# Finer interleaving of the expert FFN steps: the hidden-layer helper as a staged generator, and the weight hi/lo split issued in two parts within the expert loop

A Trainium2 kernel in raw Bass, reviewed for correctness before it was run.

## The reference

~~~python
import numpy as np
import jax
import jax.numpy as jnp
def _softmax(x, axis=-1):
    return jax.nn.softmax(x, axis=axis)
def _gelu(x):
    return jax.nn.gelu(x, approximate=True)
def _silu(x):
    return jax.nn.silu(x)
def _sigmoid(x):
    return jax.nn.sigmoid(x)
def _layernorm(x, axis=-1, eps=1e-05):
    m = jnp.mean(x, axis=axis, keepdims=True)
    v = jnp.var(x, axis=axis, keepdims=True)
    return (x - m) / jnp.sqrt(v + eps)
def _scatter_add(tgt, idx, src, axis=0):
    return tgt.at[idx].add(src)
def _segment_sum(src, seg, n):
    return jax.ops.segment_sum(src, seg, n)
kernel_name = 'mk_seq_postln_d1_jaxref_r8_b75b42'
def setup_inputs(seed: int=0):
    np.random.seed(seed)
    _w = jnp.asarray
    def _L0_attn_setup():
        import jax, jax.numpy as jnp
        import numpy as np
        H = 8
        R = 2
        D = 128
        DEG = 2
        GATE_OFFSET = 6.906768
        def _power_attention(q, k, v, log_g):
            B, T, hq, d = q.shape
            scale = 1.0 / d ** 0.5
            k = jnp.repeat(k, R, axis=2)
            v = jnp.repeat(v, R, axis=2)
            logG = jnp.cumsum(log_g, axis=1)
            logG = jnp.repeat(logG, R, axis=2)
            logG = jnp.transpose(logG, (0, 2, 1))
            qk = jnp.einsum('bthd,bshd->bhts', q, k) * scale
            a = qk ** DEG
            gate = logG[:, :, :, None] - logG[:, :, None, :]
            causal = jnp.tril(jnp.ones((T, T), dtype=bool))
            a = jnp.where(causal, a * jnp.exp(gate), 0.0)
            norm = jnp.sum(a, axis=-1) + 1e-06
            y = jnp.einsum('bhts,bshd->bthd', a, v)
            y = y / jnp.transpose(norm, (0, 2, 1))[..., None]
            return y
        key = jax.random.key(seed)
        ks = jax.random.split(key, 7)
        B, T, C = (1, 256, 256)
        q_dim = H * R * D
        kv_dim = H * D
        s = 0.02
        return {'hidden_states': jax.random.normal(ks[0], (B, T, C), dtype=jnp.float32), 'Wq': jax.random.normal(ks[1], (C, q_dim), dtype=jnp.float32) * s, 'Wk': jax.random.normal(ks[2], (C, kv_dim), dtype=jnp.float32) * s, 'Wv': jax.random.normal(ks[3], (C, kv_dim), dtype=jnp.float32) * s, 'Wg': jax.random.normal(ks[4], (C, H), dtype=jnp.float32) * s, 'Wc': jax.random.normal(ks[5], (q_dim, C), dtype=jnp.float32) * s, 'bc': jnp.zeros((C,), dtype=jnp.float32)}
    _L0_attn_in = _L0_attn_setup()
    def _L0_ffn_setup():
        import jax, jax.numpy as jnp
        import numpy as np
        TOP_K = 6
        CAP_FACTOR = 2
        def _shared_swiglu(x, wg, wu, wd):
            return jax.nn.silu(x @ wg.T) * (x @ wu.T) @ wd.T
        key = jax.random.key(seed)
        ks = jax.random.split(key, 8)
        B, S, D, E, F, FS = (4, 256, 256, 64, 176, 352)
        scale = jnp.float32(0.02)
        return {'hidden_states': jax.random.normal(ks[0], (B, S, D), jnp.float32), 'gate_w': jax.random.normal(ks[1], (E, D), jnp.float32) * scale, 'w_gate': jax.random.normal(ks[2], (E, F, D), jnp.float32) * scale, 'w_up': jax.random.normal(ks[3], (E, F, D), jnp.float32) * scale, 'w_down': jax.random.normal(ks[4], (E, D, F), jnp.float32) * scale, 'sh_gate': jax.random.normal(ks[5], (FS, D), jnp.float32) * scale, 'sh_up': jax.random.normal(ks[6], (FS, D), jnp.float32) * scale, 'sh_down': jax.random.normal(ks[7], (D, FS), jnp.float32) * scale}
    _L0_ffn_in = _L0_ffn_setup()
    _d = {'L0_attn_hidden_states': _L0_attn_in['hidden_states'], 'L0_attn_Wq': _L0_attn_in['Wq'], 'L0_attn_Wk': _L0_attn_in['Wk'], 'L0_attn_Wv': _L0_attn_in['Wv'], 'L0_attn_Wg': _L0_attn_in['Wg'], 'L0_attn_Wc': _L0_attn_in['Wc'], 'L0_attn_bc': _L0_attn_in['bc'], 'L0_ffn_gate_w': _L0_ffn_in['gate_w'], 'L0_ffn_w_gate': _L0_ffn_in['w_gate'], 'L0_ffn_w_up': _L0_ffn_in['w_up'], 'L0_ffn_w_down': _L0_ffn_in['w_down'], 'L0_ffn_sh_gate': _L0_ffn_in['sh_gate'], 'L0_ffn_sh_up': _L0_ffn_in['sh_up'], 'L0_ffn_sh_down': _L0_ffn_in['sh_down']}
    _x0 = _d['L0_attn_hidden_states']
    _d['L0_attn_hidden_states'] = jax.random.normal(jax.random.fold_in(jax.random.key(seed), 1), (4, 1024, 256), dtype=_x0.dtype)
    del _x0
    return _d
def reference(L0_attn_hidden_states, L0_attn_Wq, L0_attn_Wk, L0_attn_Wv, L0_attn_Wg, L0_attn_Wc, L0_attn_bc, L0_ffn_gate_w, L0_ffn_w_gate, L0_ffn_w_up, L0_ffn_w_down, L0_ffn_sh_gate, L0_ffn_sh_up, L0_ffn_sh_down):
    def _L0_attn_ref(hidden_states, Wq, Wk, Wv, Wg, Wc, bc):
        import jax, jax.numpy as jnp
        import numpy as np
        H = 8
        R = 2
        D = 128
        DEG = 2
        GATE_OFFSET = 6.906768
        def _power_attention(q, k, v, log_g):
            B, T, hq, d = q.shape
            scale = 1.0 / d ** 0.5
            k = jnp.repeat(k, R, axis=2)
            v = jnp.repeat(v, R, axis=2)
            logG = jnp.cumsum(log_g, axis=1)
            logG = jnp.repeat(logG, R, axis=2)
            logG = jnp.transpose(logG, (0, 2, 1))
            qk = jnp.einsum('bthd,bshd->bhts', q, k) * scale
            a = qk ** DEG
            gate = logG[:, :, :, None] - logG[:, :, None, :]
            causal = jnp.tril(jnp.ones((T, T), dtype=bool))
            a = jnp.where(causal, a * jnp.exp(gate), 0.0)
            norm = jnp.sum(a, axis=-1) + 1e-06
            y = jnp.einsum('bhts,bshd->bthd', a, v)
            y = y / jnp.transpose(norm, (0, 2, 1))[..., None]
            return y
        B, T, C = hidden_states.shape
        q = (hidden_states @ Wq).reshape(B, T, H * R, D)
        k = (hidden_states @ Wk).reshape(B, T, H, D)
        v = (hidden_states @ Wv).reshape(B, T, H, D)
        g = hidden_states @ Wg
        log_g = jax.nn.log_sigmoid(GATE_OFFSET + g.astype(jnp.float32))
        y = _power_attention(q, k, v, log_g)
        y = y.reshape(B, T, H * R * D)
        return y @ Wc + bc
    def _L0_ffn_ref(hidden_states, gate_w, w_gate, w_up, w_down, sh_gate, sh_up, sh_down):
        import jax, jax.numpy as jnp
        import numpy as np
        TOP_K = 6
        CAP_FACTOR = 2
        def _shared_swiglu(x, wg, wu, wd):
            return jax.nn.silu(x @ wg.T) * (x @ wu.T) @ wd.T
        B, S, D = hidden_states.shape
        E = gate_w.shape[0]
        x = hidden_states.reshape(-1, D)
        N = x.shape[0]
        A = N * TOP_K
        C = CAP_FACTOR * ((A + E - 1) // E)
        scores = jax.nn.softmax(x @ gate_w.T, axis=-1)
        topk_w, topk_idx = jax.lax.top_k(scores, TOP_K)
        topk_w = topk_w / (topk_w.sum(-1, keepdims=True) + 1e-20)
        flat_e = topk_idx.reshape(-1)
        flat_w = topk_w.reshape(-1)
        order = jnp.argsort(flat_e)
        se = flat_e[order]
        st = order // TOP_K
        sw = flat_w[order]
        counts = jnp.bincount(flat_e, length=E)
        offsets = jnp.cumsum(counts) - counts
        pos = jnp.arange(A) - offsets[se]
        valid = pos < C
        pos_c = jnp.minimum(pos, C - 1)
        buf = jnp.zeros((E, C, D), x.dtype).at[se, pos_c].add(jnp.where(valid[:, None], x[st], jnp.zeros((), x.dtype)))
        g = jnp.einsum('ecd,efd->ecf', buf, w_gate)
        u = jnp.einsum('ecd,efd->ecf', buf, w_up)
        eo = jnp.einsum('ecf,edf->ecd', jax.nn.silu(g) * u, w_down)
        gathered = eo[se, pos_c] * (sw * valid.astype(sw.dtype))[:, None]
        y = jnp.zeros_like(x).at[st].add(gathered).reshape(B, S, D)
        return y + _shared_swiglu(hidden_states, sh_gate, sh_up, sh_down)
    x = L0_attn_hidden_states
    x = _layernorm(x + _L0_attn_ref(x, L0_attn_Wq, L0_attn_Wk, L0_attn_Wv, L0_attn_Wg, L0_attn_Wc, L0_attn_bc), axis=-1)
    x = _layernorm(x + _L0_ffn_ref(x, L0_ffn_gate_w, L0_ffn_w_gate, L0_ffn_w_up, L0_ffn_w_down, L0_ffn_sh_gate, L0_ffn_sh_up, L0_ffn_sh_down), axis=-1)
    return x
_drawn_inputs = setup_inputs
def setup_inputs(seed=0):
    import zlib
    import numpy as np
    out = dict(_drawn_inputs(seed))
    spreads = {'L0_attn_bc': (0.0, 0.1)}
    factors = {'L0_attn_Wg': 8.0,
     'L0_ffn_gate_w': 8.0,
     'L0_ffn_w_gate': 8.0,
     'L0_ffn_w_up': 8.0,
     'L0_ffn_w_down': 8.0,
     'L0_ffn_sh_gate': 2.896,
     'L0_ffn_sh_up': 2.859,
     'L0_ffn_sh_down': 2.858}
    for name, (base, spread) in spreads.items():
        noise = np.random.default_rng([zlib.crc32(name.encode()), seed]).standard_normal(out[name].shape)
        drawn = base * np.exp(spread * noise) if base else spread * noise
        out[name] = jnp.asarray(drawn.astype(out[name].dtype))
    for name, factor in factors.items():
        out[name] = (out[name] * factor).astype(out[name].dtype)
    return out
~~~

## The kernel before

This version passed the check below.

Parts that the change does not touch are left out, as marked.

~~~python
from contextlib import ExitStack
import math
import concourse.bass as bass
from concourse import mybir
F32 = mybir.dt.float32
F32R = mybir.dt.float32r
BF16 = mybir.dt.bfloat16
I32 = mybir.dt.int32
U32 = mybir.dt.uint32
ALU = mybir.AluOpType
ACT = mybir.ActivationFunctionType
AX = mybir.AxisListType
P = 128
B, T, C = 4, 1024, 256
H, R, D = 8, 2, 128
E, F, FS, TOPK, CAP_FACTOR = 64, 176, 352, 6, 2
N = B * T
CC = C // P
TILES = T // P
GROUP = 2 * P
NG = T // GROUP
GATE_OFFSET = 6.906768
SCALE = 1.0 / D ** 0.5
NORM_EPS = 1e-6
LN_EPS = 1e-5
TOPK_EPS = 1e-20
CAP = CAP_FACTOR * ((N * TOPK + E - 1) // E)
CT = CAP // P
VH = D + 2
VW = VH + D
NOWHERE = 1 << 20
NEG = -1e30
FB = F - P
FBO = 64
GU = 2 * P + FBO + FB
KB = FBO + FB
WEIGHTS = CC * GU + 2 * C
MAIN = 512
MT = MAIN // P
ROW = C + E + 4
TOKEN_COL = C + E
NX = E + FS // F
TOKC = 512
OQ, OK, OV, OC = 0, CC * R * D, CC * (R + 1) * D, CC * (R + 2) * D
K_ID, K_TRI, K_STRICT, K_MASK, K_BASE, K_IOTA, K_END = 0, 128, 256, 384, 640, 704, 768
class Signal:
    def __init__(self, sem, step, software_dma=False):
        self.sem, self.step, self.count, self.software_dma = sem, step, 0, software_dma
class Queue:
# ... lines 50 to 86 left out
    def run(eng, items):
        for waits, issue, tells in items:
# ... lines 89 to 91 left out
            if tells is not None:
                ins.then_inc(tells.sem, tells.step)
def f32(ap):
    return ap.bitcast(F32)
def build(nc, xT, x, wall, wg, gw, bc, wffn, table, out):
    slots = nc.dram_tensor("slots", [E * CAP, ROW], F32).ap()
    y_part = [nc.dram_tensor(f"y_part{i}", [N + CAP, C], F32).ap() for i in range(2)]
    x1_dram = nc.dram_tensor("x1_dram", [N, C], F32).ap()
    x1t_dram = nc.dram_tensor("x1t_dram", [2, P, CC, N], F32).ap()
    decay_dram = nc.dram_tensor("decay_dram", [B, H, T], F32).ap()
    with ExitStack() as ctx:
        def signal(name, step=1, software_dma=False):
            return Signal(ctx.enter_context(nc.semaphore(name)), step, software_dma)
        pe, act, dve, pool, sp = Queue(), Queue(), Queue(), Queue(), Queue()
        def sb(stack, name, shape, dt=F32):
            return stack.enter_context(nc.sbuf_tensor(name, shape, dt))
        bank = [ctx.enter_context(nc.psum_tensor(f"bank{i}", [P, 512], F32)) for i in range(8)]
# ... lines 109 to 204 left out
        with ExitStack() as att:
# ... lines 206 to 565 left out
            def turn(n, g, normalised):
# ... lines 567 to 576 left out
                def later():
                    t2 = dve.put(lambda e: e.tensor_tensor(yt_lo[:, :, :], src, f32(yt_hi[:, :, :]), ALU.subtract),
                                 mm + t, s_yt_lo)
                    misc["free"][m] = t + t2
                    ready.extend(t + t2)
                put_off.append((m, later))
                return ready
            def project(n, g, ready):
                b = n // H
# ... lines 586 to 599 left out
            def route(b):
                i = b % 2
                st = {}
                L, Q = s_ln, s_route
                def layer_norm():
                    for j in range(TILES):
                        dve.put(lambda e, j=j: e.bn_stats(stats[:, j, :], acc[i][:, j, :]), tok["acc", b], L)
                        if j % 2:
                            yield
                    t = [(L, L.count)]
                    for j in range(TILES):
                        t = dve.put(lambda e, j=j: e.bn_aggr(mv[:, j, :], stats[:, j, :]), t, L)
                    t = dve.put(lambda e: e.tensor_scalar(std[:, :], mv[:, :, 1], LN_EPS, None, ALU.add), t, L)
                    t = act.put(lambda e: e.activation(std[:, :], std[:, :], ACT.Sqrt), t, s_ln_act)
                    yield
                    t = dve.put(lambda e: e.reciprocal(rstd[:, :], std[:, :]), t, L)
                    for j in range(TILES):
                        t = dve.put(lambda e, j=j: e.tensor_scalar(rows[:, j, 0:C], acc[i][:, j, :], mv[:, j, 0:1],
                                                                   rstd[:, j:j + 1], ALU.subtract, ALU.mult),
                                    t + tok.get("rows_read", []), L)
                        if j % 2:
                            yield
                    st["x1"] = tok["ln", b] = t
                    sp.put(lambda e: e.dma_start(x1_dram[b * T:(b + 1) * T, :].rearrange("(j p) c -> p j c", p=P),
# ... lines 624 to 628 left out
                def turn_x1():
                    for k in range(NG):
                        st["pair"] = turn_x1_group(k)
                        yield
                        logit_group(k, st["pair"])
                        yield
                def turn_x1_group(k):
                    m, ps, free = take_misc()
# ... lines 637 to 643 left out
                    hi, lo = x1t_hi, x1t_lo
                    t = act.put(lambda e: e.activation(hi[:, :, :], src, ACT.Copy),
                                mm + tok.get("x1t_read", []), s_x1t_hi)
                    t2 = dve.put(lambda e: e.tensor_tensor(lo[:, :, :], src, f32(hi[:, :, :]),
                                                           ALU.subtract), mm + t, s_x1t_lo)
                    misc["free"][m] = t + t2
                    ts = slice(b * T + k * GROUP, b * T + (k + 1) * GROUP)
                    sp.put(lambda e: e.dma_start(x1t_dram[0, :, :, ts], f32(hi[:, :, :])), t, s_x1t_out)
                    stored = sp.put(lambda e: e.dma_start(x1t_dram[1, :, :, ts], f32(lo[:, :, :])), t2,
                                    s_x1t_out)
                    return t, t2, stored
                def logit_group(k, pair):
                    t, t2, stored = pair
                    hi, lo = x1t_hi, x1t_lo
                    m, ps_lg, free = take_misc()
                    lg = ps_lg[:, 0:2 * E].rearrange("p (j e) -> p j e", e=E)
                    for jj in range(2):
                        js = slice(jj * P, (jj + 1) * P)
                        mm = product(lg[:, jj, :], [(hi[:, c, js], lo[:, c, js], gw_hi[:, c, :], gw_lo[:, c, :])
                                                    for c in range(CC)],
                                     t + t2 + free + tab_ready, s_misc if jj else None, first=(jj == 0))
                    tok["x1t_read"] = stored + mm
                    t = dve.put(lambda e: e.tensor_copy(shifted[:, 2 * k:2 * k + 2, :], lg), mm, s_route)
                    misc["free"][m] = t
                    st["logit"] = t
                def logits():
# ... lines 670 to 672 left out
                    t = dve.put(lambda e: e.tensor_reduce(row_max[:, :], lg, AX.X, ALU.max), mm, Q)
                    t = dve.put(lambda e: e.tensor_tensor(shifted[:, :, :], lg, wide(row_max), ALU.subtract), t, Q)
                    t = act.put(lambda e: e.activation(shifted[:, :, :], shifted[:, :, :], ACT.Exp), t, s_route_act)
                    yield
                    t = dve.put(lambda e: e.tensor_reduce(row_sum[:, :], shifted[:, :, :], AX.X, ALU.add), t, Q)
                    t = dve.put(lambda e: e.reciprocal(row_rec[:, :], row_sum[:, :]), t, Q)
                    st["t"] = dve.put(lambda e: e.tensor_tensor(scores[:, :, :], shifted[:, :, :], wide(row_rec),
                                                                ALU.mult), t, Q)
                    yield
                def top():
                    t = st["t"]
                    for j in range(TILES):
                        dve.put(lambda e, j=j: e.max(out=top8[:, j, :], in_=scores[:, j, :]), t, Q)
                    t = [(Q, Q.count)]
                    yield
                    for j in range(TILES):
                        dve.put(lambda e, j=j: e.max_index(out=top8_at[:, j, :], in_max=top8[:, j, :],
                                                           in_values=scores[:, j, :]), t, Q)
                    t = [(Q, Q.count)]
                    yield
                    t = dve.put(lambda e: e.tensor_copy(chosen_at[:, :, :], top8_at[:, :, 0:TOPK]), t, Q)
                    q4 = TILES // 4
                    iota = tab[:, K_IOTA:K_IOTA + E].unsqueeze(1).to_broadcast([P, q4 * TOPK, E])
                    for q in range(4):
                        js = slice(q * q4, (q + 1) * q4)
                        t = dve.put(lambda e, js=js: e.tensor_tensor(
                            onehot[:, :, :], chosen_at[:, js, :].rearrange("p j k -> p (j k)").unsqueeze(2)
                            .to_broadcast([P, q4 * TOPK, E]), iota, ALU.is_equal), t, Q)
                        yield
                        t = dve.put(lambda e, js=js: e.tensor_reduce(
                            chosen[:, js, :], onehot[:, :, :].rearrange("p (j k) e -> p j e k", k=TOPK), AX.X,
                            ALU.add), t, Q)
                        yield
                    st["t"] = dve.put(lambda e: e.tensor_copy(chosen_bf[:, :, :], chosen[:, :, :]), t, Q)
                def count():
# ... lines 708 to 726 left out
                    misc["free"][m] = [(Q, Q.count)]
                    yield
                    t = dve.put(lambda e: e.tensor_scalar(over[:, :, :], slot_of[:, :, :], float(CAP), float(NOWHERE),
                                                          ALU.is_ge, ALU.mult), t, Q)
                    t = dve.put(lambda e: e.tensor_tensor(
                        slot_of[:, :, :], slot_of[:, :, :],
# ... lines 733 to 735 left out
                def slot_numbers():
# ... lines 737 to 739 left out
                    for q in range(4):
                        js = slice(q * q4, (q + 1) * q4)
                        t = dve.put(lambda e, js=js: e.tensor_tensor(
                            onehot[:, :, :], chosen_at[:, js, :].rearrange("p j k -> p (j k)").unsqueeze(2)
                            .to_broadcast([P, q4 * TOPK, E]), iota, ALU.is_equal), t, Q)
                        yield
                        for jj in range(q4):
                            t2 = dve.put(lambda e, j=q * q4 + jj, jj=jj: e.tensor_tensor(
                                onehot[:, jj * TOPK:(jj + 1) * TOPK, :], onehot[:, jj * TOPK:(jj + 1) * TOPK, :],
                                slot_of[:, j:j + 1, :].to_broadcast([P, TOPK, E]), ALU.mult), t, Q)
                        t = dve.put(lambda e, js=js: e.tensor_reduce(
                            slot_f[:, js, :].rearrange("p j k -> p (j k)"), onehot[:, :, :], AX.X, ALU.add), t2, Q)
                        yield
                    st["slot"] = dve.put(lambda e: e.tensor_copy(slot_u[:, :, :], slot_f[:, :, :]),
                                         t + tok.get("rows_read", []), Q)
                    t = dve.put(lambda e: e.tensor_tensor(scores[:, :, :], scores[:, :, :], chosen[:, :, :], ALU.mult),
                                (), Q)
                    t = dve.put(lambda e: e.tensor_reduce(top_sum[:, :], scores[:, :, :], AX.X, ALU.add), t, Q)
                    t = dve.put(lambda e: e.tensor_scalar(top_sum[:, :], top_sum[:, :], TOPK_EPS, None, ALU.add), t, Q)
                    t = dve.put(lambda e: e.reciprocal(top_rec[:, :], top_sum[:, :]), t, Q)
                    st["w"] = dve.put(lambda e: e.tensor_tensor(
                        rows[:, :, C:C + E], scores[:, :, :], top_rec[:, :].unsqueeze(2).to_broadcast([P, TILES, E]),
                        ALU.mult), t + tok.get("rows_read", []), Q)
                def scatter(j):
                    for k in range(TOPK):
# ... lines 765 to 770 left out
                for stage in (layer_norm, turn_x1, logits, top, count, slot_numbers):
                    yield from stage()
                    yield
                for j in range(TILES):
                    scatter(j)
                    yield
            AHEAD = 3
            UNITS = len(units) // (B * H)
            MUST_AT, BACKGROUND_AT = (0, 2, 5, 8, 10, 11, 12, 14, 15, 16), range(1, UNITS)
            GATE_STEPS = 5
            ARGS_AT = {4: 2, 12: 3, 15: NG, 18: NG + 1}
            PREPARE_AT = 17
            LOAD_AT = {8: 0, 13: 1, 16: 2, 19: 3}
            LATE = ((3, 2), (2, 2), (2, 6), (2, 2))
            prepare_batch(0)
            load_qkv_weights(0)
            load_out_weights(0)
            for step in gates(0):
                pass
            for k in range(2):
                load_decay(0, k)
# ... lines 792 to 813 left out
            for u, (n, g, s) in enumerate(units):
# ... lines 815 to 818 left out
                if s == 0:
                    if g == 0:
                        for part in {H - 2: (H - 2, H - 1)}.get(n, (n,)) if n < H - 1 else ():
                            fill_dram(part)
                        if n + 1 < B * H:
                            if (n + 1) % H == 0:
                                gate_steps = gates((n + 1) // H)
                                must += [lambda: next(gate_steps)] * GATE_STEPS
                            must += qkv_tasks(n + 1)
                if u + AHEAD < len(units):
# ... lines 829 to 848 left out
                elif at in BACKGROUND_AT:
                    next(background, None)
                if (g, s) == (1, 1):
                    assert not [x_ for x_ in late if x_[2] < n]
# ... lines 853 to 856 left out
                    if n % H == 0 and n:
                        assert next(background, None) is None
                        background = route(n // H - 1)
                if at == PREPARE_AT and (n + 2) % H == 0 and n + 2 < B * H:
# ... lines 861 to 868 left out
            catch_up()
            assert next(background, None) is None
            last_route = route(B - 1)
            att_done = (tok["proj", B * H - 1] + [(s, s.count) for s in (
                s_acc, s_yt_hi, s_a_hi, s_a_lo, s_y, s_w_split, s_wc_split, s_mask_act, s_num, s_off, s_av, s_acc0,
                s_gate_act, s_gate_dve, s_qkv_lo, s_slots0, s_decay_out)])
        with ExitStack() as ffn:
            WS, XS, YS, HS = 4, 5, 3, 4
            w_raw_f = [sb(ffn, f"w_raw_f{i}", [P, WEIGHTS]) for i in range(2)]
            wf_hi = [sb(ffn, f"wf_hi{i}", [P, WEIGHTS], F32R) for i in range(WS)]
            wf_lo = [sb(ffn, f"wf_lo{i}", [P, WEIGHTS], F32R) for i in range(WS)]
            gate_up_w = lambda a: a[:, 0:CC * GU].rearrange("p (c f) -> p c f", c=CC)
            down_w = lambda a: a[:, CC * GU:].rearrange("p (k m) -> p k m", k=2)
            xr = [sb(ffn, f"xr{i}", [P, MT, ROW]) for i in range(XS)]
            xe_hi = [sb(ffn, f"xe_hi{i}", [P, CC, MAIN], F32R) for i in range(2)]
            xe_lo = [sb(ffn, f"xe_lo{i}", [P, CC, MAIN], F32R) for i in range(2)]
            silu_a = sb(ffn, "silu_a", [P, MAIN])
            silu_b = sb(ffn, "silu_b", [FB, MAIN])
            h_a = sb(ffn, "h_a", [P, MAIN])
            h_b = sb(ffn, "h_b", [FB, MAIN])
            ha_hi = [sb(ffn, f"ha_hi{i}", [P, MAIN], F32R) for i in range(HS)]
            ha_lo = [sb(ffn, f"ha_lo{i}", [P, MAIN], F32R) for i in range(HS)]
            hb = [sb(ffn, f"hb{i}", [KB, MAIN], F32R) for i in range(HS)]
            y_e = [sb(ffn, f"y_e{i}", [P, MT, C]) for i in range(YS)]
            c_raw = [signal(f"c_raw{i}", 16) for i in range(2)]
            c_zero, c_wh, c_wl = signal("c_zero"), signal("c_wh"), signal("c_wl")
            c_x = [signal(f"c_x{i}", 16) for i in range(2)]
            c_r = [signal(f"c_r{i}", 16) for i in range(XS)]
            c_xh, c_xl, c_t = signal("c_xh"), signal("c_xl"), signal("c_t")
            c_gu, c_silu, c_h, c_hh, c_hl, c_dn, c_y = (signal(k) for k in (
                "c_gu", "c_silu", "c_h", "c_hh", "c_hl", "c_dn", "c_y"))
            c_store = signal("c_store", 16)
            c_yd, c_count = signal("c_yd"), signal("c_count")
            c_add = [signal(f"c_add{i}", 16, software_dma=True) for i in range(2)]
            zero = att_done
            for i in range(HS):
                zero = pool.put(lambda e, i=i: e.memset(f32(hb[i][:, :]), 0.0), att_done, c_zero)
            use = {}
            job = {}
            slot_w = lambda x_id: x_id % WS if x_id < E else WS - 2 + x_id - E
            def weights_load(x_id):
                i = job["raw", x_id] = use["raw_n"] = (use.get("raw_n", -1) + 1) % 2
                job["raw_in", x_id] = sp.put(lambda e: e.dma_start(w_raw_f[i][:, :], wffn[x_id]),
                                             att_done + use.get(("raw", i), []), c_raw[i])
            def weights_split(x_id):
                i, w = job["raw", x_id], slot_w(x_id)
                free = use.get(("w_read", w), []) + att_done
                t = act.put(lambda e: e.activation(wf_hi[w][:, :], w_raw_f[i][:, :], ACT.Copy),
                            job["raw_in", x_id] + free, c_wh)
                use["raw", i] = use["w", w] = dve.put(lambda e: e.tensor_tensor(
                    wf_lo[w][:, :], w_raw_f[i][:, :], f32(wf_hi[w][:, :]), ALU.subtract), t + free, c_wl)
            gu_free = [[], []]
            def gate_up(k, w, x_hi, x_lo, width, ready):
                b0 = 3 * (k % 2)
                g_hi, g_lo = gate_up_w(wf_hi[w]), gate_up_w(wf_lo[w])
                mms = []
                for n, cols in enumerate((slice(0, P), slice(P, 2 * P), slice(2 * P, GU))):
                    m = cols.stop - cols.start
                    mms.append(product(bank[b0 + n][0:m, 0:width], [(g_hi[:, c, cols], g_lo[:, c, cols], x_hi[:, c, :],
                                                                     x_lo[:, c, :]) for c in range(CC)],
                                       ready + use["w", w] + gu_free[k % 2], c_gu))
                return mms
            def hidden_a(k, width, mms):
                b0, i = 3 * (k % 2), k % HS
                free = use.get(("h", i), [])
                ga, ua = bank[b0][:, 0:width], bank[b0 + 1][:, 0:width]
                s, h = silu_a[:, 0:width], h_a[:, 0:width]
                t = act.put(lambda e: e.activation(s, ga, ACT.Silu), mms[0] + use.get("silu_a_read", []), c_silu)
                d = dve.put(lambda e: e.tensor_tensor(h, ua, s, ALU.mult), mms[1] + t + use.get("h_a_read", []), c_h)
                use["silu_a_read"] = d
                t2 = act.put(lambda e: e.activation(ha_hi[i][:, 0:width], h, ACT.Copy), d + free, c_hh)
                l = dve.put(lambda e: e.tensor_tensor(ha_lo[i][:, 0:width], h, f32(ha_hi[i][:, 0:width]), ALU.subtract),
                            t2 + d + free, c_hl)
                use["h_a_read"] = l
                gu_free[k % 2] = t + d
            def hidden_b(k, width, mms):
                b0, i = 3 * (k % 2), k % HS
                free = use.get(("h", i), []) + zero
                gb, ub = bank[b0 + 2][0:FB, 0:width], bank[b0 + 2][FBO:KB, 0:width]
                s, h = silu_b[:, 0:width], h_b[:, 0:width]
                t = act.put(lambda e: e.activation(s, gb, ACT.Silu), mms[2] + use.get("silu_b_read", []), c_silu)
                d = dve.put(lambda e: e.tensor_tensor(h, ub, s, ALU.mult), t + use.get("h_b_read", []), c_h)
                use["silu_b_read"] = d
                t2 = act.put(lambda e: e.activation(hb[i][0:FB, 0:width], h, ACT.Copy), d + free, c_hh)
                l = dve.put(lambda e: e.tensor_tensor(hb[i][FBO:KB, 0:width], h, f32(hb[i][0:FB, 0:width]), ALU.subtract),
                            t2 + d + free, c_hl)
                use["h_b_read"] = l
                gu_free[k % 2] = gu_free[k % 2] + t + d
                job["h", k] = t2 + l
            def down(steps, t0, dst, needs, first):
                mms = []
                for k, w in steps:
                    i, ts = k % HS, slice(t0, t0 + P)
                    d_hi, d_lo = down_w(wf_hi[w]), down_w(wf_lo[w])
                    mms += [(ha_hi[i][:, ts], d_hi[:, 0, :]), (ha_hi[i][:, ts], d_lo[:, 0, :]),
                            (ha_lo[i][:, ts], d_hi[:, 0, :]),
                            (hb[i][:, ts], d_hi[0:KB, 1, :]), (hb[i][:, ts], d_lo[0:KB, 1, :])]
                for n, (a, b_) in enumerate(mms):
                    done = pe.put(lambda e, a=a, b_=b_, n=n: e.matmul(dst, a, b_, start=(first and n == 0),
                                                                      stop=(n == len(mms) - 1), skip_group_check=True),
                                  needs if n == 0 else (), c_dn if n == len(mms) - 1 else None)
                return done
            sh = (E, E + 1)
            k = 0
            M = N // MAIN
            def shared_load(m):
                i, r = m % 2, m % XS
                ms = slice(m * MAIN, (m + 1) * MAIN)
                stores = x1_stored[m * MAIN // T]
                need = stores + use.get(("xe", i), []) + att_done
                sp.put(lambda e: e.dma_start(f32(xe_hi[i][:, :, :]), x1t_dram[0, :, :, ms]), need, c_x[i])
                job["x", m] = sp.put(lambda e: e.dma_start(f32(xe_lo[i][:, :, :]), x1t_dram[1, :, :, ms]), (), c_x[i])
                job["r", m] = sp.put(lambda e: e.dma_start(
                    xr[r][:, :, 0:C], x1_dram[ms, :].rearrange("(j p) c -> p j c", p=P)), use.get(("xr", r), []), c_r[r])
            def shared_up(m):
                nonlocal k
                i = m % 2
                job["k", m] = k
                for w in sh:
                    mms = gate_up(k, slot_w(w), xe_hi[i][:, :, :], xe_lo[i][:, :, :], MAIN, job["x", m])
                    hidden_a(k, MAIN, mms)
                    hidden_b(k, MAIN, mms)
                    k += 1
                use["xe", i] = [(c_gu, c_gu.count)]
            def shared_down(m):
                r, y, k0 = m % XS, m % YS, job["k", m]
                steps = [(k0, slot_w(sh[0])), (k0 + 1, slot_w(sh[1]))]
                for pair in range(MAIN // GROUP):
                    q, ps, free = take_misc()
                    for jj in range(2):
                        mm = down(steps, (2 * pair + jj) * P, ps[:, jj * C:(jj + 1) * C],
                                  job["h", k0] + job["h", k0 + 1] + free, jj == 0)
                    t = dve.put(lambda e, ps=ps, pair=pair: e.tensor_tensor(
                        y_e[y][:, 2 * pair:2 * pair + 2, :], ps[:, :].rearrange("p (j c) -> p j c", c=C),
                        xr[r][:, 2 * pair:2 * pair + 2, 0:C], ALU.add),
                        mm + job["r", m] + use.get(("y", y), []) + att_done, c_yd)
                    misc["free"][q] = t
                for kk, w in steps:
                    use["h", kk % HS] = mm
                    use["w_read", w] = mm
                use["xr", r] = t
                use["y", y] = use["stored"] = sp.put(lambda e: e.dma_start(y_part[0][m * MAIN:(m + 1) * MAIN, :].rearrange(
                    "(j p) c -> p j c", p=P), y_e[y][:, :, :]), t, c_store)
            def expert_load(x_id, r, first, tiles):
                s0 = x_id * CAP + first * P
                job["xr", r] = sp.put(lambda e: e.dma_start(
                    xr[r][:, 0:tiles, :], slots[s0:s0 + tiles * P, :].rearrange("(j p) c -> p j c", p=P)),
                    tok["scatter"] + use.get(("xr", r), []), c_r[r])
            def expert_turn(r, i, tiles):
                for pair in range(tiles // 2):
                    q, ps, free = take_misc()
                    for jj in range(2):
                        for c in range(CC):
                            mm = pe.put(lambda e, jj=jj, c=c, ps=ps, pair=pair: e.transpose(
                                ps[:, c * GROUP + jj * P:c * GROUP + (jj + 1) * P],
                                xr[r][:, 2 * pair + jj, c * P:(c + 1) * P], ident),
                                job["xr", r] + free, c_t if (jj, c) == (1, CC - 1) else None)
                    src = ps[:, :].rearrange("p (c t) -> p c t", c=CC)
                    ts = slice(pair * GROUP, (pair + 1) * GROUP)
                    free = use.get(("xe", i), [])
                    t = act.put(lambda e, src=src, ts=ts: e.activation(xe_hi[i][:, :, ts], src, ACT.Copy), mm + free, c_xh)
                    t2 = dve.put(lambda e, src=src, ts=ts: e.tensor_tensor(xe_lo[i][:, :, ts], src, f32(xe_hi[i][:, :, ts]),
                                                                           ALU.subtract), mm + t + free, c_xl)
                    misc["free"][q] = t + t2
                job["xe", i] = t + t2
            def expert_down(x_id, kk, r, y, tiles):
                part = x_id % 2
                for j in range(tiles):
                    q, ps, free = take_misc()
                    mm = down([(kk, slot_w(x_id))], j * P, ps[:, 0:C], job["h", kk] + free, True)
                    t = act.put(lambda e, j=j, ps=ps: e.activation(y_e[y][:, j, :], ps[:, 0:C], ACT.Copy,
                                                                   scale=xr[r][:, j, C + x_id:C + x_id + 1]),
                                mm + use.get(("y", y), []), c_y)
                    misc["free"][q] = t
                    added = pool.put(lambda e, j=j: e.indirect_dma_start(
                        out=y_part[part], out_offset=bass.IndirectOffsetOnAxis(
                            ap=xr[r][:, j, TOKEN_COL:TOKEN_COL + 1].bitcast(U32), axis=0),
                        in_=y_e[y][:, j, :], in_offset=None, bounds_check=N + CAP - 1, oob_is_err=True,
                        compute_op=ALU.add), t + use["stored"] + use.get(("added", part), []), c_add[part])
                use["h", kk % HS] = mm
                use["w_read", slot_w(x_id)] = mm
                use["added", part] = use["y", y] = use["xr", r] = added
            for x_id in sh:
                weights_load(x_id)
            shared_load(0)
            shared_load(1)
            for x_id in sh:
                weights_split(x_id)
            def route_some(count):
                for _ in range(count):
                    next(last_route, None)
            route_some(12)
            shared_up(0)
            for m in range(M):
                if m + 1 < M:
                    shared_up(m + 1)
                route_some(5)
                shared_down(m)
                route_some(4)
                if m + 2 < M:
                    shared_load(m + 2)
                if m < 2:
                    weights_load(m)
                if m in (2, 3):
                    weights_split(m - 2)
            for step in last_route:
                pass
            counted = dve.put(lambda e: e.tensor_copy(counts[:, :], taken[0:1, :]), [(s_route, s_route.count)], c_count)
            for x_id in range(2):
                expert_load(x_id, x_id % XS, 0, MT)
            weights_load(2)
            weights_split(2)
            weights_load(3)
            expert_turn(0, 0, MT)
            step = {}
            for x_id in range(E):
                if x_id + 4 < E:
                    weights_load(x_id + 4)
                if x_id + 2 < E:
                    expert_load(x_id + 2, (x_id + 2) % XS, 0, MT)
                if x_id + 1 < E:
                    expert_turn((x_id + 1) % XS, (x_id + 1) % 2, MT)
                i = x_id % 2
                step[x_id] = k
                mms = gate_up(k, slot_w(x_id), xe_hi[i][:, :, :], xe_lo[i][:, :, :], MAIN, job["xe", i])
                use["xe", i] = mms[2]
                hidden_a(k, MAIN, mms)
                if x_id:
                    expert_down(x_id - 1, k - 1, (x_id - 1) % XS, (x_id - 1) % YS, MT)
                hidden_b(k, MAIN, mms)
                k += 1
                if x_id + 3 < E:
                    weights_split(x_id + 3)
            expert_down(E - 1, k - 1, (E - 1) % XS, (E - 1) % YS, MT)
            for x_id in range(E):
                for q in (pe, act, dve, pool, sp):
                    q.begin_if()
                weights_load(x_id)
                expert_load(x_id, 0, MT, CT - MT)
                weights_split(x_id)
                expert_turn(0, 0, CT - MT)
                width = (CT - MT) * P
                mms = gate_up(k, slot_w(x_id), xe_hi[0][:, :, 0:width], xe_lo[0][:, :, 0:width], width, job["xe", 0])
                use["xe", 0] = mms[2]
                hidden_a(k, width, mms)
                hidden_b(k, width, mms)
                expert_down(x_id, k, 0, 0, CT - MT)
                k += 1
                for q in (pe, act, dve, pool, sp):
                    q.end_if(counted, lambda e, x_id=x_id: e.value_load(counts[0:1, x_id:x_id + 1], min_val=0, max_val=N) > MAIN)
            DT = 4
            part1 = [sb(ffn, f"part1_{i}", [P, DT, C]) for i in range(2)]
            d_in = [signal(f"d_in{i}", 16) for i in range(2)]
            d_sum, d_dve, d_act = signal("d_sum"), signal("d_dve"), signal("d_act")
            d_out = signal("d_out", 16)
            all_added = use["added", 0] + use["added", 1]
            for n in range(N // (DT * P)):
                i = n % 2
                y = acc[i][:, 0:DT, :]
                ns = slice(n * DT * P, (n + 1) * DT * P)
                st_, mv_, sd, rs = (stats[:, i * DT:(i + 1) * DT, :], mv[:, i * DT:(i + 1) * DT, :],
                                    std[:, i * DT:(i + 1) * DT], rstd[:, i * DT:(i + 1) * DT])
                sp.put(lambda e, ns=ns, y=y: e.dma_start(y, y_part[0][ns, :].rearrange("(j p) c -> p j c", p=P)),
                       all_added + tok["ln", B - 1] + tok["ln", B - 2] + tok.get(("out", n - 2), []), d_in[i])
                got = sp.put(lambda e, ns=ns, i=i: e.dma_start(part1[i][:, :, :], y_part[1][ns, :].rearrange(
                    "(j p) c -> p j c", p=P)), tok.get(("sum", n - 2), []), d_in[i])
                t = tok["sum", n] = pool.put(lambda e, y=y, i=i: e.tensor_tensor(y, y, part1[i][:, :, :], ALU.add), got,
                                             d_sum)
                for j in range(DT):
                    dve.put(lambda e, j=j, y=y, st_=st_: e.bn_stats(st_[:, j, :], y[:, j, :]), t, d_dve)
                t = [(d_dve, d_dve.count)]
                for j in range(DT):
                    t2 = dve.put(lambda e, j=j, st_=st_, mv_=mv_: e.bn_aggr(mv_[:, j, :], st_[:, j, :]),
                                 t + tok.get(("norm", n - 2), []), d_dve)
                t = dve.put(lambda e, mv_=mv_, sd=sd: e.tensor_scalar(sd, mv_[:, :, 1], LN_EPS, None, ALU.add), t2, d_dve)
                t = act.put(lambda e, sd=sd: e.activation(sd, sd, ACT.Sqrt), t, d_act)
                t = dve.put(lambda e, sd=sd, rs=rs: e.reciprocal(rs, sd), t, d_dve)
                for j in range(DT):
                    t2 = dve.put(lambda e, j=j, y=y, mv_=mv_, rs=rs: e.tensor_scalar(
                        y[:, j, :], y[:, j, :], mv_[:, j, 0:1], rs[:, j:j + 1], ALU.subtract, ALU.mult), t, d_dve)
                tok["norm", n] = t2
                tok["out", n] = sp.put(lambda e, ns=ns, y=y: e.dma_start(out[ns, :].rearrange(
                    "(j p) c -> p j c", p=P), y), t2, d_out)
            for s in (d_out, c_store, s_x1_out, s_x1t_out, s_decay_out, s_slots0):
                sp.items.append(([(s.sem, s.count)], lambda e: None, None))
# ... lines 1154 to 1157 left out
        block.gpsimd(lambda e: Queue.run(e, pool.items))
        block.scalar(lambda e: Queue.run(e, act.items))
        block.vector(lambda e: Queue.run(e, dve.items))
        block.tensor(lambda e: Queue.run(e, pe.items))
def constants(np):
# ... lines 1163 to 1169 left out
    t[:, K_IOTA:K_IOTA + E] = np.arange(E)
    return t
def kernel(**inputs):
    import numpy as np
# ... lines 1174 to 1187 left out
    gu = wffn[:, :, 0:CC * GU].reshape(NX, P, CC, GU)
    for o, block in ((0, gate[:, 0:P]), (P, up[:, 0:P]), (2 * P, gate[:, P:]), (2 * P + FBO, up[:, P:])):
        gu[:, :, :, o:o + block.shape[1]] = block.reshape(NX, -1, CC, P).transpose(0, 3, 2, 1)
    wffn[:, :, 0:CC * GU] = gu.reshape(NX, P, CC * GU)
    dn = np.concatenate([get("L0_ffn_w_down").transpose(0, 2, 1), get("L0_ffn_sh_down").T.reshape(FS // F, F, C)])
    wffn[:, :, CC * GU:CC * GU + C] = dn[:, 0:P]
    for o in (0, FBO):
        wffn[:, o:o + FB, CC * GU + C:] = dn[:, P:]
    arrays = {
        "xT": x.T.reshape(CC, P, N).transpose(1, 0, 2), "x": x, "wall": wall, "wg": chunks(get("L0_attn_Wg")),
# ... lines 1198 to 1201 left out
    aps = [nc.dram_tensor(k, v.shape, mybir.dt.from_np(v.dtype), kind="ExternalInput").ap() for k, v in arrays.items()]
    out = nc.dram_tensor("out_rows", (N, C), F32, kind="ExternalOutput").ap()
    build(nc, *aps, out)
    result = run(nc, [arrays], core_ids=[0])
    return result.results[0]["out_rows"].reshape(B, T, C)
~~~

## The change

The change aims to keep ScalarE and VectorE from stalling on each other in the routed-expert loop. The two hidden helpers become one generator with four stages. The weight split issues its ScalarE half at once and returns a closure for its VectorE half, so both halves can sit in the gaps between the hidden stages of the current expert. The token-row load is queued ahead of the weight load, and the shared experts and the overflow passes run the same pieces straight through.

~~~diff
--- before.py
+++ after.py
@@ -914,10 +914,12 @@
                 i, w = job["raw", x_id], slot_w(x_id)
                 free = use.get(("w_read", w), []) + att_done
                 t = act.put(lambda e: e.activation(wf_hi[w][:, :], w_raw_f[i][:, :], ACT.Copy),
                             job["raw_in", x_id] + free, c_wh)
-                use["raw", i] = use["w", w] = dve.put(lambda e: e.tensor_tensor(
-                    wf_lo[w][:, :], w_raw_f[i][:, :], f32(wf_hi[w][:, :]), ALU.subtract), t + free, c_wl)
+                def low():
+                    use["raw", i] = use["w", w] = dve.put(lambda e: e.tensor_tensor(
+                        wf_lo[w][:, :], w_raw_f[i][:, :], f32(wf_hi[w][:, :]), ALU.subtract), t + free, c_wl)
+                return low
             gu_free = [[], []]
             def gate_up(k, w, x_hi, x_lo, width, ready):
                 b0 = 3 * (k % 2)
                 g_hi, g_lo = gate_up_w(wf_hi[w]), gate_up_w(wf_lo[w])
@@ -927,35 +929,33 @@
                     mms.append(product(bank[b0 + n][0:m, 0:width], [(g_hi[:, c, cols], g_lo[:, c, cols], x_hi[:, c, :],
                                                                      x_lo[:, c, :]) for c in range(CC)],
                                        ready + use["w", w] + gu_free[k % 2], c_gu))
                 return mms
-            def hidden_a(k, width, mms):
+            def hidden(k, width, mms):
                 b0, i = 3 * (k % 2), k % HS
                 free = use.get(("h", i), [])
                 ga, ua = bank[b0][:, 0:width], bank[b0 + 1][:, 0:width]
-                s, h = silu_a[:, 0:width], h_a[:, 0:width]
-                t = act.put(lambda e: e.activation(s, ga, ACT.Silu), mms[0] + use.get("silu_a_read", []), c_silu)
-                d = dve.put(lambda e: e.tensor_tensor(h, ua, s, ALU.mult), mms[1] + t + use.get("h_a_read", []), c_h)
+                gb, ub = bank[b0 + 2][0:FB, 0:width], bank[b0 + 2][FBO:KB, 0:width]
+                sa, ha = silu_a[:, 0:width], h_a[:, 0:width]
+                sb_, hb32 = silu_b[:, 0:width], h_b[:, 0:width]
+                t = act.put(lambda e: e.activation(sa, ga, ACT.Silu), mms[0] + use.get("silu_a_read", []), c_silu)
+                yield
+                d = dve.put(lambda e: e.tensor_tensor(ha, ua, sa, ALU.mult), mms[1] + t + use.get("h_a_read", []), c_h)
                 use["silu_a_read"] = d
-                t2 = act.put(lambda e: e.activation(ha_hi[i][:, 0:width], h, ACT.Copy), d + free, c_hh)
-                l = dve.put(lambda e: e.tensor_tensor(ha_lo[i][:, 0:width], h, f32(ha_hi[i][:, 0:width]), ALU.subtract),
-                            t2 + d + free, c_hl)
-                use["h_a_read"] = l
-                gu_free[k % 2] = t + d
-            def hidden_b(k, width, mms):
-                b0, i = 3 * (k % 2), k % HS
-                free = use.get(("h", i), []) + zero
-                gb, ub = bank[b0 + 2][0:FB, 0:width], bank[b0 + 2][FBO:KB, 0:width]
-                s, h = silu_b[:, 0:width], h_b[:, 0:width]
-                t = act.put(lambda e: e.activation(s, gb, ACT.Silu), mms[2] + use.get("silu_b_read", []), c_silu)
-                d = dve.put(lambda e: e.tensor_tensor(h, ub, s, ALU.mult), t + use.get("h_b_read", []), c_h)
-                use["silu_b_read"] = d
-                t2 = act.put(lambda e: e.activation(hb[i][0:FB, 0:width], h, ACT.Copy), d + free, c_hh)
-                l = dve.put(lambda e: e.tensor_tensor(hb[i][FBO:KB, 0:width], h, f32(hb[i][0:FB, 0:width]), ALU.subtract),
-                            t2 + d + free, c_hl)
-                use["h_b_read"] = l
-                gu_free[k % 2] = gu_free[k % 2] + t + d
-                job["h", k] = t2 + l
+                t2 = act.put(lambda e: e.activation(ha_hi[i][:, 0:width], ha, ACT.Copy), d + free, c_hh)
+                yield
+                tb = act.put(lambda e: e.activation(sb_, gb, ACT.Silu), mms[2] + use.get("silu_b_read", []), c_silu)
+                db = dve.put(lambda e: e.tensor_tensor(hb32, ub, sb_, ALU.mult), tb + use.get("h_b_read", []), c_h)
+                use["silu_b_read"] = db
+                use["h_a_read"] = dve.put(lambda e: e.tensor_tensor(ha_lo[i][:, 0:width], ha, f32(ha_hi[i][:, 0:width]),
+                                                                    ALU.subtract), t2 + d + free, c_hl)
+                gu_free[k % 2] = t + d + tb + db
+                yield
+                tb2 = act.put(lambda e: e.activation(hb[i][0:FB, 0:width], hb32, ACT.Copy), db + free + zero, c_hh)
+                use["h_b_read"] = dve.put(lambda e: e.tensor_tensor(hb[i][FBO:KB, 0:width], hb32, f32(hb[i][0:FB, 0:width]),
+                                                                    ALU.subtract), tb2 + db + free, c_hl)
+                job["h", k] = tb2 + use["h_a_read"] + use["h_b_read"]
+                yield
             def down(steps, t0, dst, needs, first):
                 mms = []
                 for k, w in steps:
                     i, ts = k % HS, slice(t0, t0 + P)
@@ -985,10 +985,10 @@
                 i = m % 2
                 job["k", m] = k
                 for w in sh:
                     mms = gate_up(k, slot_w(w), xe_hi[i][:, :, :], xe_lo[i][:, :, :], MAIN, job["x", m])
-                    hidden_a(k, MAIN, mms)
-                    hidden_b(k, MAIN, mms)
+                    for step in hidden(k, MAIN, mms):
+                        pass
                     k += 1
                 use["xe", i] = [(c_gu, c_gu.count)]
             def shared_down(m):
                 r, y, k0 = m % XS, m % YS, job["k", m]
@@ -1052,9 +1052,9 @@
                 weights_load(x_id)
             shared_load(0)
             shared_load(1)
             for x_id in sh:
-                weights_split(x_id)
+                weights_split(x_id)()
             def route_some(count):
                 for _ in range(count):
                     next(last_route, None)
             route_some(12)
@@ -1069,50 +1069,55 @@
                     shared_load(m + 2)
                 if m < 2:
                     weights_load(m)
                 if m in (2, 3):
-                    weights_split(m - 2)
+                    weights_split(m - 2)()
             for step in last_route:
                 pass
             counted = dve.put(lambda e: e.tensor_copy(counts[:, :], taken[0:1, :]), [(s_route, s_route.count)], c_count)
             for x_id in range(2):
                 expert_load(x_id, x_id % XS, 0, MT)
             weights_load(2)
-            weights_split(2)
+            weights_split(2)()
             weights_load(3)
             expert_turn(0, 0, MT)
             step = {}
             for x_id in range(E):
+                if x_id + 2 < E:
+                    expert_load(x_id + 2, (x_id + 2) % XS, 0, MT)
                 if x_id + 4 < E:
                     weights_load(x_id + 4)
-                if x_id + 2 < E:
-                    expert_load(x_id + 2, (x_id + 2) % XS, 0, MT)
                 if x_id + 1 < E:
                     expert_turn((x_id + 1) % XS, (x_id + 1) % 2, MT)
                 i = x_id % 2
                 step[x_id] = k
                 mms = gate_up(k, slot_w(x_id), xe_hi[i][:, :, :], xe_lo[i][:, :, :], MAIN, job["xe", i])
                 use["xe", i] = mms[2]
-                hidden_a(k, MAIN, mms)
+                h_steps = hidden(k, MAIN, mms)
+                next(h_steps)
+                if x_id + 3 < E:
+                    split_lo = weights_split(x_id + 3)
+                next(h_steps)
+                if x_id + 3 < E:
+                    split_lo()
+                next(h_steps)
                 if x_id:
                     expert_down(x_id - 1, k - 1, (x_id - 1) % XS, (x_id - 1) % YS, MT)
-                hidden_b(k, MAIN, mms)
+                next(h_steps)
                 k += 1
-                if x_id + 3 < E:
-                    weights_split(x_id + 3)
             expert_down(E - 1, k - 1, (E - 1) % XS, (E - 1) % YS, MT)
             for x_id in range(E):
                 for q in (pe, act, dve, pool, sp):
                     q.begin_if()
                 weights_load(x_id)
                 expert_load(x_id, 0, MT, CT - MT)
-                weights_split(x_id)
+                weights_split(x_id)()
                 expert_turn(0, 0, CT - MT)
                 width = (CT - MT) * P
                 mms = gate_up(k, slot_w(x_id), xe_hi[0][:, :, 0:width], xe_lo[0][:, :, 0:width], width, job["xe", 0])
                 use["xe", 0] = mms[2]
-                hidden_a(k, width, mms)
-                hidden_b(k, width, mms)
+                for step in hidden(k, width, mms):
+                    pass
                 expert_down(x_id, k, 0, 0, CT - MT)
                 k += 1
                 for q in (pe, act, dve, pool, sp):
                     q.end_if(counted, lambda e, x_id=x_id: e.value_load(counts[0:1, x_id:x_id + 1], min_val=0, max_val=N) > MAIN)
~~~

## The check

The check is the build for the chip, then a run in the instruction-level simulator with its race detector on. The run must end, and the outputs must be finite and agree with the reference within bounds. The ways it can end:

A. it passes
B. a data race: two accesses to the same memory (SBUF, PSUM or DRAM) that nothing orders, a PSUM bank conflict among them
C. a semaphore race: a wait that different increments can meet, or an increment or clear that is not ordered with a wait and can change what the wait sees
D. deadlock or hang: instructions wait on each other for ever, whether the build finds the cycle, the simulator stops, or the run times out
E. NaN or inf turns up in an output or on the way
F. wrong values: finite, but they differ from the reference by more than the check allows
G. a read of memory that was never written or still holds another tile's data, or an access out of bounds
H. the build refuses the kernel: no space, an operand or instruction that the hardware rules do not allow, or a check of the builder such as low-precision accumulation
I. the chip stops the program with an error

## The review, before the run

**Weight slots `wf_hi[w]`, `wf_lo[w]` (riskiest).** There are `WS = 4` slots and `slot_w(x_id) = x_id % WS`. Expert `x_id + 3` therefore lands in slot `(x_id + 3) % 4 = (x_id - 1) % 4`, the slot of expert `x_id - 1`. The last reader of that slot is `down` of expert `x_id - 1`, which is queued in trip `x_id` by `expert_down(x_id - 1, ...)`. Only that call records the reader, with `use["w_read", slot_w(x_id)] = mm`.

Before the change, `weights_split(x_id + 3)` came at the end of the trip, after `expert_down`, so `free = use.get(("w_read", w), []) + att_done` picked up that matmul. Now both `split_lo = weights_split(x_id + 3)` and `split_lo()` run before `expert_down(x_id - 1, ...)`. `free` is computed at the `weights_split` call, so it holds the previous owner's token.

Trip 0 splits expert 3 into slot 3. Its `w_read` comes from the last `shared_down`, and no expert down is pending, so this trip is safe.

Trip 1 splits expert 4 into slot 0. No `expert_down` has run and the shared experts use slots 2 and 3, so `("w_read", 0)` does not exist and `free` is only `att_done`. The ScalarE copy into `wf_hi[0]` waits on `raw_in` of expert 4 and, by queue order, on `silu_a` of expert 1, which needs only `mms[0]` of gate_up(1). On TensorE, `down` of expert 0 comes after all of gate_up(1) and still reads `wf_hi[0]` and `wf_lo[0]`.

Other edges that could order the pair:
- `down` waits on `job["h", k-1]` from the previous trip and on the misc bank's `free`. With gate/up on banks 0–5, two banks appear to remain. Tiles 0 and 1 then wait on `expert_turn`'s copies, which ScalarE queues before the split. Neither tile is ordered against the write.
- Tiles 2 and 3 wait on `expert_down`'s own ScalarE copies, queued after the split. They would follow the `wf_hi` overwrite and read expert 4's weights. The VectorE write of `wf_lo` stays unordered against all four tiles.
- gate_up(x_id-1) is safe: it precedes `mms[0]` of gate_up(x_id), which `silu_a` waits for.

The same pattern recurs on trips 1 to 60. The down matmuls would mix two experts' weights, so values would also be wrong if the run went on.

**Raw buffers.** `weights_load(x_id + 4)` needs the split of `x_id + 2`, whose `low` ran one trip earlier and set `use["raw", i]`. No load falls between the two halves of a split. Safe.

**Closures.** `i, w, t, free` are local to each `weights_split` call, and `k` is a generator parameter. Four `next` calls meet four yields, and `job["h", k]` is set before the last one. Safe.

**silu, h, ha, hb.** Each `use[...]` token that `hidden` sets is set before the next generator starts, and `use["h", i]` is set by the down call before the generator four steps later reads it. `job["h", k]` omits `t2`, but `h_a_read` waited on it. The VectorE write of `hb` drops its direct wait on `zero`, but `tb2` carries it. Safe.

**PSUM.** `gu_free[k % 2] = t + d + tb + db` is set in the third stage, before gate_up two steps later reads it. Safe.

**Deadlock.** In trip order, after `expert_turn`'s copies, ScalarE issues silu_a, split-hi, ha_hi, silu_b, four y copies, hb. VectorE issues, after `expert_turn`'s subtracts, mult a, split-lo, mult b, ha_lo, hb_lo. Every wait points to an item queued earlier. The swapped SP loads wait on older trips. No cycle.

**Shapes, dtypes, numerics.** Operands are unchanged from the passing version. Reusing the name `step` in the overflow loop is harmless.

**Least trust:** `split_lo = weights_split(x_id + 3)` placed ahead of `expert_down(x_id - 1, ...)`.

Chances: A 3%, B 87%, C 1%, D 1%, E 1%, F 5%, G 1%, H 1%, I 0%.

Forecast: B

## The result

The version failed with a data race.

~~~text
RaceCondition: Single-core race (core 0)
READ(wf_hi0) without proper synchronization with prior op WRITE(wf_hi0) which is Activation instruction #2498, but this READ is only synchronized with Activation instructions through #2495.
Prior Instruction I-13051 : ACT Activation wait:S[c_raw0]>=64 out=[dt.float32r@wf_hi0_set:[[1248, 128], [1, 1248]]] in=[dt.float32@w_raw_f0_set:[[1248, 128], [1, 1248]], 0, 1, 0] func=ActivationFunctionType.Copy  update:S[c_wh]++1
Current Instruction I-45150 :  PE Matmult wait:S[c_xl]>=5 out=[dt.float32@bank6_set:[[512, 128], [1, 256]]] in=[dt.float32r@wf_hi0_set+736:[[1248, 128], [1, 256]], dt.float32r@ha_hi0_set:[[512, 128], [1, 128]]] start_tensor_calc=True stop_tensor_calc=False tile_size=(128, 128) tile_position=(0, 0) 
~~~

## The repair

A later version passed the same check. Against the failing version:

~~~diff
--- before.py
+++ after.py
@@ -1071,39 +1071,37 @@
                     weights_load(m)
                 if m in (2, 3):
                     weights_split(m - 2)()
             for step in last_route:
                 pass
             counted = dve.put(lambda e: e.tensor_copy(counts[:, :], taken[0:1, :]), [(s_route, s_route.count)], c_count)
             for x_id in range(2):
                 expert_load(x_id, x_id % XS, 0, MT)
             weights_load(2)
-            weights_split(2)()
-            weights_load(3)
             expert_turn(0, 0, MT)
             step = {}
             for x_id in range(E):
                 if x_id + 2 < E:
                     expert_load(x_id + 2, (x_id + 2) % XS, 0, MT)
-                if x_id + 4 < E:
-                    weights_load(x_id + 4)
+                if x_id + 3 < E:
+                    weights_load(x_id + 3)
                 if x_id + 1 < E:
                     expert_turn((x_id + 1) % XS, (x_id + 1) % 2, MT)
                 i = x_id % 2
                 step[x_id] = k
                 mms = gate_up(k, slot_w(x_id), xe_hi[i][:, :, :], xe_lo[i][:, :, :], MAIN, job["xe", i])
                 use["xe", i] = mms[2]
                 h_steps = hidden(k, MAIN, mms)
                 next(h_steps)
-                if x_id + 3 < E:
-                    split_lo = weights_split(x_id + 3)
+                if x_id + 2 < E:
+                    split_lo = weights_split(x_id + 2)
                 next(h_steps)
-                if x_id + 3 < E:
+                if x_id + 2 < E:
                     split_lo()
                 next(h_steps)
                 if x_id:
                     expert_down(x_id - 1, k - 1, (x_id - 1) % XS, (x_id - 1) % YS, MT)
                 next(h_steps)
                 k += 1
             expert_down(E - 1, k - 1, (E - 1) % XS, (E - 1) % YS, MT)
             for x_id in range(E):
                 for q in (pe, act, dve, pool, sp):
~~~

## Which parts matter

Each of these was run through the same check:

- only the part of the repair at lines 1087 to 1088 (from `if x_id + 4 < E:`) of the failing version: failed with a data race ("RaceCondition: Single-core race (core 0) / WRITE(w_raw_f1) without proper synchronization with prior op WRITE(w_raw_f1) that updates c_raw1 to 48, but this WRITE only waited on c_raw1 >= 32. Both are SDMA packets (numbered per (queue, engine) ring, over the whole run, in the order their producers registered them): prior is packets on HWDGE queue of SP (qSPDynamicHW) engines 0,1,2,3,4,5,6,7,8,9,10,11,12,13,14,15 (#359 on engine 0); current is packets on HWDGE queue of SP (qSPDynamicHW) engines 0,1,2,3,4,5,6,7,8,9,10,11,12,13,14,15 (#363 on engine 0): same")
- only the part of the repair at lines 1097 to 1100 (from `if x_id + 3 < E:`) of the failing version: failed with a data race ("RaceCondition: Single-core race (core 0) / WRITE(w_raw_f1) without proper synchronization with prior op WRITE(w_raw_f1) that updates c_raw1 to 48, but this WRITE only waited on c_raw1 >= 32. Both are SDMA packets (numbered per (queue, engine) ring, over the whole run, in the order their producers registered them): prior is packets on HWDGE queue of SP (qSPDynamicHW) engines 0,1,2,3,4,5,6,7,8,9,10,11,12,13,14,15 (#359 on engine 0); current is packets on HWDGE queue of SP (qSPDynamicHW) engines 0,1,2,3,4,5,6,7,8,9,10,11,12,13,14,15 (#363 on engine 0): same")
- the repair without its part at lines 1080 to 1081 (from `weights_split(2)()`) of the failing version: failed with a data race ("RaceCondition: Single-core race (core 0) / WRITE(w_raw_f1) without proper synchronization with prior op WRITE(w_raw_f1) that updates c_raw1 to 48, but this WRITE only waited on c_raw1 >= 32. Both are SDMA packets (numbered per (queue, engine) ring, over the whole run, in the order their producers registered them): prior is packets on HWDGE queue of SP (qSPDynamicHW) engines 0,1,2,3,4,5,6,7,8,9,10,11,12,13,14,15 (#359 on engine 0); current is packets on HWDGE queue of SP (qSPDynamicHW) engines 0,1,2,3,4,5,6,7,8,9,10,11,12,13,14,15 (#363 on engine 0): same")
- the repair without its part at lines 1097 to 1100 (from `if x_id + 3 < E:`) of the failing version: failed with a data race ("RaceCondition: Single-core race (core 0) / WRITE(w_raw_f0) without proper synchronization with prior op WRITE(w_raw_f0) that updates c_raw0 to 48, but this WRITE only waited on c_raw0 >= 32. Both are SDMA packets (numbered per (queue, engine) ring, over the whole run, in the order their producers registered them): prior is packets on HWDGE queue of SP (qSPDynamicHW) engines 0,1,2,3,4,5,6,7,8,9,10,11,12,13,14,15 (#358 on engine 0); current is packets on HWDGE queue of SP (qSPDynamicHW) engines 0,1,2,3,4,5,6,7,8,9,10,11,12,13,14,15 (#362 on engine 0): same")

## Why

The fault is an order of queueing in the expert loop. `split_lo = weights_split(x_id + 3)` and `split_lo()` now stand ahead of `expert_down(x_id - 1, ...)`. With `WS = 4`, expert `x_id + 3` has slot `(x_id + 3) % 4`, the same slot as expert `x_id - 1`. That expert's down matmuls are still its pending readers, and they are recorded only at the end of `expert_down`, by `use["w_read", slot_w(x_id)] = mm`. `weights_split` computes `free` when it is called, so it cannot contain them.

The message can be counted to trip 1.
- **Writer:** raw buffer 0 receives the first shared expert (`E`) and then experts 0, 2 and 4, so `c_raw0` runs 16, 32, 48, 64. The write waiting on `S[c_raw0]>=64` is expert 4's copy into slot 0.
- **Reader:** the shared experts use 16 steps, so expert 0 has k = 16 and hidden slot 0. `CC * GU` = 2 × 368 = 736, so `wf_hi0_set+736` is the down weight, and `ha_hi0_set` from offset 0 is token tile 0. The reader is the first matmul of `expert_down(0, ...)`.
- **Missing order:** `c_xl` rises by 2 per `expert_turn` (experts 0, 1, 2), so `c_xl>=5` is the freeing of a misc bank by the first pair of expert 2. On ScalarE in trip 1 the queue is: first pair copy, second pair copy, `silu_a` of expert 1, split of expert 4. The split is three places after the first pair copy, which fits #2498 against #2495. Nothing the matmul waits on reaches the split, and the split waits on nothing the matmul tells.

The split hunk of the repair removes this. Trip `x_id` now splits expert `x_id + 2` into slot `(x_id - 2) % 4`. The down of expert `x_id - 2` was queued in trip `x_id - 1`, so `free` holds its `c_dn` token. That is a real ordering and therefore a cure. It gives up one trip of split-ahead distance.

The other two hunks keep the raw buffers consistent with the new distance. Expert 2 is split in trip 0, and expert 3 is loaded in trip 0, each exactly once. That the hunks must move together shows in the partial runs:
- **Pre-loop lines kept** (the load-only, split-only and "without 1080 to 1081" runs): expert 3 is loaded before the loop into raw buffer 1, bringing `c_raw1` to 48. The load into that buffer in trip 1 comes before any split of it, so it inherits only the split of expert 1, which waited for 32. That is the message printed.
- **Split hunk left out:** expert 2 is never split. Trip 1 loads expert 4 over it in raw buffer 0 with only expert 0's split behind it, hence 48 against 32.

These messages are new faults made by half a schedule change. Each run stops at its first race, so they do not show whether the `wf_hi` race was still present. By the code, it was wherever the split stayed at `x_id + 3`. No run holds the pre-loop and split hunks without the load hunk.

The `hidden` generator and the swapped SP loads stay in the passing version, so they are not the cause. Keeping distance 3 and moving both halves of the split after `expert_down` should also work, as the older order did; not run.

## On a chip

It would do harm on a chip. The architecture page of the Trainium skill says engines run in parallel and synchronise only through semaphores, and none keeps the split behind the down matmuls, so those matmuls could read another expert's weights with no error. By the code, tiles 2 and 3 wait on ScalarE copies queued after the overwrite of `wf_hi`, so they would read the wrong weights in any timing; no chip run is shown.

## The review in hindsight

The review was right, and for the right reason. The deciding step was to reduce the slot of expert `x_id + 3` to that of `x_id - 1`, and then to notice that `free` is computed at the `weights_split` call, before `expert_down(x_id - 1, ...)` records its matmul.

It named trip 1, expert 4 and slot 0, which are the trip, expert and slot that the message's semaphore counts give. It also closed the side door correctly: "Tiles 0 and 1 then wait on `expert_turn`'s copies, which ScalarE queues before the split". That is the `c_xl>=5` wait and the #2495 of the report.

Its remark that values would also be wrong, with tiles 2 and 3 ordered after the overwrite, follows from the code, but no run tested it. The race came first, as it forecast. No real flaw appears in the parts that the runs touch.

## What to carry to other kernels

When dependencies are recorded in a table as the code queues work, moving a producer ahead of the call that records the buffer's last reader silently drops the wait. After such a move, reduce the prefetch distance modulo the slot count, find which earlier owner holds that slot, and check that its last read is recorded before the new write's wait list is taken from the table. When a prefetch distance changes, change the loads, the consumers and the work before the loop together: every run above that moved only some of them raced on the raw buffers.
